# A change to a kernel

A Trainium2 kernel in raw Bass. Each change is traced through the code before it is run; then its result is given, and at the end why.

## The inputs

From the reference program:

~~~python
kernel_name = 'mk_flamingo_gated_d2_seqx_r8_9a86ac'
~~~

The reference program's inputs, by name, type and shape:

~~~text
x: float32 [4, 256, 256]
ctx_512: float32 [4, 256, 64]
g_xattn: float32 [2]
g_ffn: float32 [2]
L0_xattn_W0: float32 [8, 64, 32]
L0_xattn_a_self0: float32 [8, 32]
L0_xattn_a_neigh0: float32 [8, 32]
L0_xattn_b0: float32 [8, 32]
L0_xattn_W1: float32 [8, 256, 32]
L0_xattn_a_self1: float32 [8, 32]
L0_xattn_a_neigh1: float32 [8, 32]
L0_xattn_b1: float32 [8, 32]
L0_ffn_gate_w: float32 [704, 256]
L0_ffn_up_w: float32 [704, 256]
L0_ffn_down_w: float32 [256, 704]
L0_ffn_gate_s: float32 [704]
L0_ffn_up_s: float32 [704]
L0_ffn_down_s: float32 [256]
L1_xattn_Wq: float32 [64, 64]
L1_xattn_Wk: float32 [64, 64]
L1_xattn_gamma_raw: float32 []
L1_ffn_gate_w: float32 [8, 256]
L1_ffn_w1: float32 [8, 512, 256]
L1_ffn_w2: float32 [8, 256, 512]
L1_ffn_w3: float32 [8, 512, 256]
~~~

## The kernel

This version passes the check below. Parts that the changes do not touch are left out, as marked.

~~~python
from contextlib import ExitStack
import concourse.bass as bass
from concourse import mybir
F32, I32, U32, BF16 = mybir.dt.float32, mybir.dt.int32, mybir.dt.uint32, mybir.dt.bfloat16
ALU = mybir.AluOpType
ACT = mybir.ActivationFunctionType
AX = mybir.AxisListType
P = 128
B, N, C = 4, 256, 256
T = B * N // P
D = 64
H, FO = 8, 32
# ... lines 13 to 17 left out
E, F = 8, 512
TOPK = max(1, int(N * 0.3))
# ... lines 20 to 22 left out
SLOTS = 2 * B * N
EARLY = (0, 1, 2, 3, 4, 7, 5, 6)
LATE = (1, 2, 3, 4, 5, 6, 7, 0)
STATIC = 2 * E - 1
OVER = 14
# ... lines 28 to 34 stand in the diff
HN = HT * P
EPS = 1e-5
BIG = 1e10
LEAD, ULPS, LOGIT = 2e4, 2.0 ** -21, 2000.0
APART = (LEAD / BIG + ULPS * 17.0) ** 2
def rows(ap):
# ... lines 41 to 44 left out
    return flat.rearrange("(a n) -> a n", a=1).to_broadcast([P, n])
def build(nc, x_in, ctxT_in, g_xattn, g_ffn, gamma, w0_in, w0T_in, b0_in, w1_in, w1T_in, a_in, b1_in,
          gw_in, uw_in, dw_in, gs_in, us_in, ds_in, wq_in, wk_in, rg_in, e1_in, e3_in, e2_in,
          out, force_general=False):
    xn3_dram = nc.dram_tensor("xn3_rows", [B * N, C], F32, kind="Internal").ap()
    f_dram = [nc.dram_tensor(f"graph_rows{b}", [N, C], F32, kind="Internal").ap() for b in range(B)]
    ctx = ExitStack()
    with ctx:
        def sb(name, shape, dt=F32):
            return ctx.enter_context(nc.sbuf_tensor(name, shape, dt))
        def sem(name):
            return ctx.enter_context(nc.semaphore(name))
        PS = ctx.enter_context(nc.psum_tensor("PS", [P, 8, 512], F32))
        ident = sb("ident", [P, P])
        ident16 = sb("ident16", [P, P], BF16)
        ones = sb("ones", [P, P])
        before = sb("before", [P, P])
# ... lines 62 to 67 left out
        iota_b = sb("iota_b", [P, NL])
        iota_s = sb("iota_s", [P, SIDES * NO])
# ... lines 70 to 73 left out
        x = sb("x", [P, T, C])
        ctxT = sb("ctxT", [D, B * N])
# ... lines 76 to 78 left out
        b1 = sb("b1", [P, C])
# ... lines 80 to 88 left out
        dw = e2[:, 5 * 1024:5 * 1024 + IT * C].rearrange("p (k n) -> p k n", k=IT)
        gs = sb("gs", [P, IT])
        us = sb("us", [P, IT])
        dsr = sb("dsr", [P, C])
# ... lines 93 to 96 left out
        mask = e3[:, 7 * 1024:7 * 1024 + 2 * N].rearrange("p (t c) -> p t c", t=2)
        hot = e1[:, 2 * 1024:3 * 1024].bitcast(BF16).rearrange("p (t c) -> p t c", t=T)
        hotT = e1[:, 3 * 1024:4 * 1024].bitcast(BF16).rearrange("p (b m c) -> p b m c", b=B, m=2)
# ... lines 100 to 102 left out
        h0T = sb("h0T", [P, 2, B * N])
        chosen = sb("chosen", [P, T], BF16)
        gix = sb("gix", [P, T], U32)
# ... lines 106 to 108 left out
        zb = sb("zb", [P, HT * C])
        zc = sb("zc", [P, HT * C])
        xn = sb("xn", [P, HT, C])
# ... lines 112 to 120 left out
        sim = sb("sim", [P, T, N])
        work = sb("work", [P, 2, N])
        a2 = sb("a2", [P, T, N])
# ... lines 124 to 150 left out
        gctxT = sb("gctxT", [D, N])
        gfeat = e2[:, 4 * 1024 + 256:4 * 1024 + 256 + 2 * WX].rearrange("p (t c) -> p t c", t=2)
        gD = sb("gD", [P, 2, P])
        gEa = e2[:, 7 * 1024:7 * 1024 + 2 * N].rearrange("p (a n) -> p a n", a=2)
        gEb = e2[:, 7 * 1024 + 2 * N:8 * 1024].rearrange("p (a n) -> p a n", a=2)
# ... lines 156 to 158 left out
        gout = e1[:, 7 * 1024:7 * 1024 + 2 * C].rearrange("p (t c) -> p t c", t=2)
        sc = sb("sc", [P, T, E])
        mx8 = sb("mx8", [P, T, 8])
        ix8 = sb("ix8", [P, T, 8], U32)
# ... lines 163 to 187 left out
        ecmp = sb("ecmp", [P, SIDES * NO, E])
        which = ecmp[:, 0:16, :].rearrange("p a b -> p (a b)").rearrange("p (t n) -> p t n", t=T)
        eblk = sb("eblk", [P, SIDES * NO])
        eoff = sb("eoff", [P, SIDES * NO], I32)
# ... lines 192 to 198 left out
        spf = sb("spf", [P, 2 * T])
        RA = sb("RA", [P, 5, 2 * HT, E], BF16)
        RB = sb("RB", [P, 6, 2 * T, NL], BF16)
        PA = h0T[:, 0, 0:4 * P].bitcast(BF16).rearrange("p (t n) -> p t n", t=2 * HT)
# ... lines 203 to 214 stand in the diff
        hhT = [hT[:, 2 + q, :] for q in range(2)]
        xgT = [hT[:, 5, q * C:(q + 1) * C].rearrange("p (k n) -> p k n", k=2) for q in range(2)]
        held1, held3 = [xnT[:, m].rearrange("p k n -> p (k n)") for m in range(2)]
        held2 = zb[:, :]
# ... lines 219 to 234 left out
        pool_passed = sem("pool_passed")
# ... lines 236 to 273 left out
        feat_stored = [sem(f"feat_stored{b}") for b in range(B)]
# ... lines 275 to 307 left out
        gidx_set = sem("gidx_set")
        gathered = [sem(f"gathered{s}") for s in range(E)]
        xgT_done = sem("xgT_done")
        xgT_copied = sem("xgT_copied")
        up1_done = sem("up1_done")
        up3_done = sem("up3_done")
        silu_ready = sem("silu_ready")
# ... lines 315 to 322 stand in the diff
        y_done = sem("y_done")
        y_scaled = sem("y_scaled")
        sidx_set = sem("sidx_set")
        scattered = sem("scattered")
# ... lines 327 to 337 left out
        LIST_AT = ((2, 0), (6, C), (7, 0), (5, 0))
# ... lines 339 to 369 left out
        DVE_ORDER = [("hidden_elu", 0), ("top", 0), ("hot", 0), ("feat_elu", 0, 0), ("hidden_elu", 1), ("feat_elu", 0, 1), ("index", 0),
# ... lines 371 to 382 left out
                     ("ids", 0), ("odds", 0), ("ffn_down", 2),
# ... lines 384 to 387 left out
                     ("onehots", 1), ("gate", 3), ("odds", 1), ("ranks", 1), ("gate", 4), ("tokens", 1), ("ids", 1), ("experts", 0),
                     ("gate", 5), ("shares", 1), ("gate", 6), ("coefs", 1)]
        POOL_ORDER = [("gather_rows", 0), ("gather_rows", 1), ("norm_var", 0), ("spread", 0), ("spread", 1), ("gather_rows", 2),
# ... lines 391 to 394 left out
                      ("scatter", 0), ("scatter", 1), ("scatter", 2), ("scatter", 3), ("gather", 8), ("scatter", 4), ("gather", 9),
                      ("scatter", 5), ("gather", 10), ("scatter", 6), ("gather", 11), ("scatter", 7), ("gather", 12), ("scatter", 8),
# ... lines 397 to 403 left out
        def pairs_in_use(engine):
            engine.wait_ge(blocks_ready, 1)
            return engine.value_load(blocks[0:1, 1:2], min_val=0, max_val=OVER // 2)
        def expert_in(engine, u, side):
            return engine.value_load(eoff[0:1, bass.ds(u * SIDES + side, 1)], min_val=0, max_val=(E - 1) * 1024)
# ... lines 409 to 414 left out
        def kept_in(j):
            return j % E if j < STATIC else 1
        block = ctx.enter_context(nc.Block())
        @block.sync
        def _(sp):
# ... lines 420 to 441 left out
            for b in range(B):
# ... lines 443 to 473 left out
        def _(pool):
            done = [0]
            def own(ins):
                done[0] += 1
                ins.then_inc(pool_done, 1)
                pool.wait_ge(pool_done, done[0])
            pool.memset(ones[:, :], 1.0).then_inc(ones_ready, 1)
            pool.memset(nhalf[:, :], -0.5).then_inc(consts, 1)
            pool.memset(one8[:, :], 1.0).then_inc(consts, 1)
            own(pool.memset(ident[:, :], 0.0))
            pool.affine_select(out=ident[:, :], in_=ident[:, :], compare_op=ALU.not_equal, fill=1.0,
# ... lines 485 to 493 left out
            own(pool.iota(iota_s[:, :], [[1, SIDES * NO]], base=1 - SIDES, channel_multiplier=0, **small))
            pool.iota(iota_q[:, :], [[FEW, QUEUES]], base=P, channel_multiplier=0, **small).then_inc(consts, 1)
# ... lines 496 to 498 left out
            pool.memset(iota_c[:, 0:1], float((E - 1) * P)).then_inc(consts, 1)
            pool.iota(iota_b[:, :], [[1, NL]], base=0, channel_multiplier=0, **small).then_inc(consts, 1)
            pool.memset(Os[:, :, :, 0:HT - 1], 0.0).then_inc(consts, 1)
            for h in range(2):
                pool.iota(token[:, 0, h * 2 * HT:(h + 1) * 2 * HT], [[0, 2], [P, HT]], base=h * HT * P - PAD,
# ... lines 504 to 508 left out
            pool.tensor_copy(ident16[:, :], ident[:, :]).then_inc(consts, 1)
            pool.memset(half_power[:, :], 0.5).then_inc(consts, 1)
            pool.memset(norms[:, :], 0.0).then_inc(consts, 1)
            own(pool.iota(node[:, :], [[P, 2]], base=0, channel_multiplier=1, **small))
            pool.tensor_copy(node16[:, :], node[:, :]).then_inc(consts, 1)
            pool.wait_ge(consts, CONSTS)
# ... lines 515 to 524 stand in the diff
                pool.wait_ge(var_ready, n + 1)
                pool.tensor_tensor(rstd[:, first:first + tiles], veps[:, first:first + tiles],
                                   nhalf[:, 0:tiles], ALU.pow).then_inc(rstd_ready, 1)
            def spread(h):
                cols = slice(h * HT, (h + 1) * HT)
# ... lines 530 to 532 left out
            def gather_rows(b):
                pool.wait_ge(index_ready, b // 2 + 1)
                pool.wait_ge(feat_stored[b], 16)
                for t in range(2 * b, 2 * b + 2):
                    pool.sem_inc(pool_passed)
                    pool.indirect_dma_start(
                        out=picked[:, t, :], out_offset=None, in_=f_dram[b],
                        in_offset=bass.IndirectOffsetOnAxis(ap=gix[:, t:t + 1], axis=0),
                        bounds_check=last_node, oob_is_err=False).then_inc(row_picked[t], 16)
# ... lines 542 to 544 left out
            def gather(j):
# ... lines 546 to 551 left out
                if j >= E:
                    pool.wait_ge(xgT_done, j - E + 1)
                pool.sem_inc(pool_passed)
                pool.indirect_dma_start(
                    out=xg[j % E], out_offset=None, in_=xn3_dram[0:(HN, B * N)[h], :],
                    in_offset=bass.IndirectOffsetOnAxis(ap=ids[h][:, at:at + 1], axis=0),
                    bounds_check=(half_bound, bound)[h], oob_is_err=False).then_inc(gathered[j % E], 16)
            def scatter(j):
                h, at = place(j)
                if j == 0:
                    pool.wait_ge(out_stored[0], 16)
                    pool.wait_ge(out_stored[1], 16)
                if j == E:
                    pool.wait_ge(out_stored[2], 16)
                    pool.wait_ge(out_stored[3], 16)
                pool.wait_ge(y_scaled, j + 1)
                if j:
                    pool.wait_ge(scattered, 16 * j)
                pool.sem_inc(pool_passed)
                pool.indirect_dma_start(
                    out=out, out_offset=bass.IndirectOffsetOnAxis(ap=ids[h][:, at:at + 1], axis=0),
# ... lines 573 to 579 stand in the diff
                    out=xg[q], out_offset=None, in_=xn3_dram,
# ... lines 581 to 597 stand in the diff
                elif name == "spread":
                    spread(*at)
                elif name == "gather_rows":
                    gather_rows(*at)
                elif name == "gather":
                    gather(*at)
# ... lines 604 to 630 stand in the diff
            act.dma_start(wq[:, :], wq_in).then_inc(qk_loaded, 16)
            act.dma_start(wk[:, :], wk_in).then_inc(qk_loaded, 16)
            act.dma_start(b0[:, :], b0_in).then_inc(b0_loaded, 16)
            act.dma_start(w1T, w1T_in.rearrange("(k p) n -> p k n", p=P)).then_inc(logits_loaded, 16)
            act.dma_start(avec, a_in.rearrange("l (k p) n -> p l k n", p=P)).then_inc(logits_loaded, 16)
# ... lines 636 to 641 left out
            def mix_in(h):
                act.wait_ge(qk_done, 1)
                act.activation(mix, PS[0:D, 2, 0:D], copy).then_inc(qk_copied, 1)
            def queries(h):
                for q in range(2):
                    act.wait_ge(qk_done, q + 2)
                    act.activation(th[0:D, q, :], PS[0:D, 2 + q, :], copy).then_inc(qk_copied, 1)
            def sims(h):
                for q in range(2 * h, 2 * h + 2):
                    act.wait_ge(sim_done, q + 1)
                    act.activation(sim[:, 2 * q:2 * q + 2, :],
                                   PS[:, SIM_BANK[q], :].rearrange("p (a n) -> p a n", a=2),
                                   copy, scale=1.0 / 16.0).then_inc(sim_copied, 1)
            def weights(h):
                act.wait_ge(wa_done, 1)
                w0a, w1a = PS[0:D, 1, 0:2 * H], PS[:, 1, 2 * H:6 * H]
                act.activation(w0x[:, H * FO:WX], w0a, copy)
                act.activation(w1x[:, :, H * FO:WX], w1a.rearrange("p (k n) -> p k n", k=2), copy)
# ... lines 660 to 681 left out
            def sigmoids(h):
# ... lines 683 to 685 left out
                act.activation(half(a2, h), half(a2, h), copy, bias=1.0).then_inc(sig_ready, 1)
            def graph_hot(h):
                for b in range(2):
                    act.wait_ge(hotT_done, 2 * h + b + 1)
                    act.activation(hotT[:, 2 * h + b, :, :], PS[:, HOT_BANK[h] + b, :].rearrange("p (m n) -> p m n", m=2),
                                   copy).then_inc(hotT_copied, 1)
            def choice(h):
                act.wait_ge(choice_done, h + 1)
                act.activation(chosen[:, h * HT:(h + 1) * HT], PS[:, HOT_BANK[h], 0:HT], copy).then_inc(choice_copied, 1)
# ... lines 695 to 708 left out
            def general_path():
                with act.Fori(0, B) as b:
# ... lines 711 to 722 left out
                act.wait_ge(general, 1 + B * BATCH_STEPS)
# ... lines 724 to 728 left out
            def turn_ffn(q):
                h, at = q // 2, (q % 2) * 2 * P
                act.wait_ge(xnT_done, XT["turn_ffn", q] + 1)
                act.activation(xnT[:, h, :, at:at + 2 * P],
                               PS[:, FFN_TURN_BANK + q % 2, :].rearrange("p (k n) -> p k n", k=2), copy).then_inc(xnT_copied, 1)
            def turn_moe(p):
# ... lines 735 to 739 left out
                act.activation(xnT[:, t // HT, :, at:at + n * P], turned, copy).then_inc(xnT_copied, 1)
# ... lines 741 to 775 left out
            def copy_x_over(j, q):
                act.wait_ge(xgT_done, j + 1)
                act.activation(xgT[q], PS[:, 4, q * 256:(q + 1) * 256].rearrange("p (k n) -> p k n", k=2),
                               copy).then_inc(xgT_copied, 1)
# ... lines 780 to 790 left out
            def copy_hhT(o, q):
                act.wait_ge(hhT_done, o + 1)
                act.activation(hhT[q], PS[:, 5, :], copy).then_inc(hhT_copied, 1)
            def scale_y(j):
# ... lines 795 to 798 left out
                if j >= E:
                    act.wait_ge(scattered, 16 * (j - E + 1 if j < STATIC else 10))
                act.activation(yv[kept_in(j)], PS[:, Y_BANK, (j % 2) * C:(j % 2 + 1) * C], copy,
                               scale=coef[h][:, at:at + 1]).then_inc(y_scaled, 1)
            def scale_y_over(j, q):
# ... lines 804 to 809 stand in the diff
                         gates=gates_in, graph_check=graph_check, turn_ffn=turn_ffn, ffn_up=ffn_up, turn_moe=turn_moe)
            for name, *at in ACT_ORDER:
                if name in steps:
                    steps[name](*at)
            for j in range(7, STATIC + 1):
                silu(j)
                copy_x(j + 1)
                scale_y(j - 1)
            pairs = pairs_in_use(act)
            with act.Fori(0, pairs) as i:
                for q in range(2):
                    j = i * 2 + (STATIC + 1 + q)
                    act.wait_ge(gated, j - 1)
                    silu_over(j, q)
# ... lines 824 to 835 stand in the diff
            def own(ins):
                done[0] += 1
                ins.then_inc(dve_done, 1)
                dve.wait_ge(dve_done, done[0])
# ... lines 840 to 876 left out
            def move(n, h):
                cols = slice(h * HT, (h + 1) * HT)
                dve.wait_ge(row_counted[h], n)
                own(dve.tensor_scalar(step[:, cols], signs[:, cols], 0.5 / SLOPES[n - 1],
                                      (N / 2 - AIM) / SLOPES[n - 1], ALU.mult, ALU.add))
# ... lines 882 to 888 left out
            def below(h):
# ... lines 890 to 916 left out
                own(dve.tensor_scalar(above[:, cols], above[:, cols], -1.0, float(TOPK - 1), ALU.mult, ALU.add))
                own(dve.tensor_tensor(which[:, cols, :], iota_p[:, 0:16].unsqueeze(1).to_broadcast([P, HT, 16]),
                                      above[:, cols].unsqueeze(2).to_broadcast([P, HT, 16]), ALU.is_equal))
                own(dve.tensor_reduce(found[:, 0, cols], which[:, cols, :], AX.X, ALU.add))
                own(dve.tensor_tensor(which[:, cols, :], which[:, cols, :], top16[:, cols, :], ALU.mult))
                own(dve.tensor_reduce(bar[:, 3, cols], which[:, cols, :], AX.X, ALU.add))
                own(dve.tensor_reduce(found[:, 1, 2 * h:2 * h + 1], found[:, 0, cols], AX.X, ALU.min))
# ... lines 924 to 937 left out
            def search_in_full(h):
# ... lines 939 to 941 left out
                with dve.Fori(0, HT) as t:
                    tile = sim[:, h * HT:(h + 1) * HT, :].rearrange("p t n -> p (t n)")[:, bass.ds(t * N, N)]
# ... lines 944 to 957 left out
                    dve.tensor_copy(bar[:, 3, h * HT:(h + 1) * HT][:, bass.ds(t, 1)], top8[:, k:k + 1]).then_inc(s, 1)
# ... lines 959 to 979 left out
            def lead_check(h):
                own(dve.tensor_tensor(lead[:, :], top[:, :, 0], top[:, :, 1], ALU.subtract))
                dve.wait_ge(x_squared, 2)
                dve.tensor_scalar(far[:, :], squares[:, :], APART / C, APART * EPS, ALU.mult, ALU.add)
                own(dve.tensor_tensor(lead[:, :], lead[:, :], lead[:, :], ALU.mult))
                own(dve.tensor_tensor(apart[:, :].rearrange("p (a t) -> p a t", a=2),
                                      lead[:, :].rearrange("p (a t) -> p a t", a=2),
                                      far[:, :].unsqueeze(2).to_broadcast([P, 2, HT]), ALU.is_gt))
                own(dve.tensor_reduce(far[:, 0:1], apart[:, :], AX.X, ALU.min))
# ... lines 989 to 1000 left out
            def scale_down(h):
# ... lines 1002 to 1004 left out
                dve.tensor_tensor(dw[:, :, :], dw[:, :, :], dsr[:, :].unsqueeze(1).to_broadcast([P, IT, C]),
# ... lines 1006 to 1028 left out
            def index(h):
                cols = slice(h * HT, (h + 1) * HT)
                dve.wait_ge(composed, h + 1)
                dve.tensor_scalar(gix[:, cols], PS[:, HOT_BANK[h], 8:8 + HT], float(N - 1), None, ALU.min).then_inc(index_ready, 1)
# ... lines 1033 to 1045 left out
            def general_path():
                g = general
                dve.memset(gnm[:, :], 0.0).then_inc(g, 1)
                def heads(start, at, b):
                    with dve.Fori(0, H) as hd:
                        k = start + hd * HEAD_STEPS + at
                        dve.wait_ge(g, k)
                        for m in range(2):
                            ins = dve.tensor_scalar(gD[:, m, :], ident[:, :],
                                                    gfeat[:, m, bass.ds(hd + (H * FO + H), 1)], None, ALU.mult)
                        ins.then_inc(g, 1)
                        dve.wait_ge(g, k + 2)
                        for m in range(2):
                            ins = dve.tensor_scalar(gEa[:, m, :], PS[:, 6, 0:N],
                                                    gfeat[:, m, bass.ds(hd + H * FO, 1)], None, ALU.add)
# ... lines 1061 to 1070 left out
                        dve.tensor_reduce(gnm[:, :], gEb[:, :, :], AX.X, ALU.max, negate=True).then_inc(g, 1)
# ... lines 1072 to 1076 left out
                        for m in range(2):
                            ins = dve.tensor_scalar(gout[:, m, bass.ds(hd * FO, FO)],
# ... lines 1079 to 1081 left out
                with dve.Fori(0, B) as b:
                    start = b * BATCH_STEPS + 1
                    dve.wait_ge(g, start)
                    dve.tensor_copy(gctxT[:, :], ctxT[:, bass.ds(b * N, N)])
                    for m in range(2):
                        ins = dve.bn_stats(gstat[:, m, :], flat[:, bass.ds(b * (2 * C) + m * C, C)])
# ... lines 1088 to 1099 left out
                    for m in range(2):
                        ins = dve.tensor_scalar(mask[:, m, :], flat[:, bass.ds(b * (2 * C) + m * C, C)], gmv[:, m, 0:1],
# ... lines 1102 to 1108 left out
                    for m in range(2):
                        ins = dve.tensor_scalar(gEa[:, m, :], PS[:, 6, m * N:(m + 1) * N], b0[:, m:m + 1], 0.0,
# ... lines 1111 to 1115 left out
                    for m in range(2):
                        ins = dve.scalar_tensor_tensor(out=gout[:, m, :], in0=PS[:, 6, m * N:(m + 1) * N],
# ... lines 1118 to 1125 left out
                    dve.tensor_tensor(gout[:, :, :], gout[:, :, :], b1[:, :].unsqueeze(1).to_broadcast([P, 2, C]),
# ... lines 1127 to 1134 left out
                    xb = flat[:, bass.ds(b * (2 * C), 2 * C)]
                    dve.scalar_tensor_tensor(out=xb, in0=gEb[:, :, :].rearrange("p a c -> p (a c)"), scalar=tg[:, 0:1],
                                             in1=xb, op0=ALU.mult, op1=ALU.add).then_inc(g, 1)
                dve.wait_ge(g, 1 + B * BATCH_STEPS)
                dve.memset(tg[:, 0:1], 0.0).then_inc(g, 1)
                dve.wait_ge(g, 2 + B * BATCH_STEPS)
# ... lines 1141 to 1184 left out
            def attn_scale(p):
# ... lines 1186 to 1192 left out
                dve.sem_inc(attn_scales)
            def attn_out(p):
# ... lines 1195 to 1197 left out
                dve.scalar_tensor_tensor(out=xp, in0=z[t // HT][:, (t % HT) * C:(t % HT + n) * C],
# ... lines 1199 to 1222 left out
            def onehots(h):
                cols = slice(h * HT, (h + 1) * HT)
                own(dve.tensor_copy(idxf[:, cols, :], ix8[:, cols, 0:2]))
                for k in range(2):
                    ins = dve.tensor_tensor(O[:, h, k], iota_e[:, :].unsqueeze(1).to_broadcast([P, HT, E]),
                                            idxf[:, cols, k].unsqueeze(2).to_broadcast([P, HT, E]), ALU.is_equal)
# ... lines 1229 to 1235 left out
            def odds(h):
                cols = slice(h * HT, (h + 1) * HT)
                for k in range(2):
                    ins = dve.tensor_tensor(Dk[:, h, k], mx8[:, cols, k].unsqueeze(2).to_broadcast([P, HT, E]), sc[:, cols, :],
# ... lines 1240 to 1242 left out
            def shares(h):
# ... lines 1244 to 1248 left out
                for k in range(2):
                    ins = dve.tensor_tensor(Fk[:, h, k], mx8[:, cols, k].unsqueeze(2).to_broadcast([P, HT, E]), ab[:, h],
# ... lines 1251 to 1257 left out
                own(dve.tensor_reduce(mk[:, h], by_choice(Ek, h), AX.X, ALU.add))
# ... lines 1259 to 1264 left out
                if h == 0:
                    for n in range(3):
                        ins = dve.tensor_tensor(RA[:, 2 + n], by_choice(O, 0),
                                                parts[:, 0, n].unsqueeze(2).to_broadcast([P, 2 * HT, E]), ALU.mult)
                else:
                    for n in range(3):
                        for g in range(2):
                            cols = slice(g * 2 * HT, (g + 1) * 2 * HT)
                            ins = dve.tensor_tensor(RB[:, 3 + n, cols], RB[:, 0, cols],
                                                    parts[:, g, n].unsqueeze(2).to_broadcast([P, 2 * HT, NL]), ALU.mult)
                ins.then_inc(rh_ready, 1)
            def tokens(h):
                if h == 0:
                    for n in range(2):
                        ins = dve.tensor_tensor(RA[:, n], by_choice(O, 0),
                                                token[:, n, 0:2 * HT].unsqueeze(2).to_broadcast([P, 2 * HT, E]), ALU.mult)
                else:
                    own(dve.tensor_tensor(RB[:, 0], iota_b[:, :].unsqueeze(1).to_broadcast([P, 2 * T, NL]),
                                          sjf[:, :].unsqueeze(2).to_broadcast([P, 2 * T, NL]), ALU.is_equal))
                    for n in range(2):
                        ins = dve.tensor_tensor(RB[:, 1 + n], RB[:, 0],
                                                token[:, n, :].unsqueeze(2).to_broadcast([P, 2 * T, NL]), ALU.mult)
                ins.then_inc(rh_ready, 1)
            def places(to, at, n):
                for m in range(0, n, 4):
                    dve.tensor_tensor(to[:, m:m + 4, :], iota_p[:, :].unsqueeze(1).to_broadcast([P, 4, P]),
                                      at[:, m:m + 4].unsqueeze(2).to_broadcast([P, 4, P]), ALU.is_equal)\
# ... lines 1292 to 1296 left out
            def of_choice(a, h):
                return a[:, h, :, 0:HT].rearrange("p e t -> p t e").unsqueeze(1).to_broadcast([P, 2, HT, E])
            def ranks_early():
                read_tally(0)
                own(dve.tensor_tensor(Fk[:, 0], O[:, 0], of_choice(tally, 0), ALU.mult))
                own(dve.tensor_reduce(first_rank[:, :], by_choice(Fk, 0), AX.X, ALU.add))
                places(PA, first_rank, 2 * HT)
            def spare_slots(h):
                own(dve.tensor_scalar(cap[:, :], tally[:, 0, :, HT], float(P), None, ALU.min))
                dve.tensor_tensor(spare[:, :], tally[:, 0, :, HT], cap[:, :], ALU.subtract)
                own(dve.tensor_tensor(slot[:, 0], tally[:, 0, :, 0:HT], cap[:, :].unsqueeze(2).to_broadcast([P, E, HT]),
                                      ALU.subtract))
                own(dve.tensor_scalar(early[:, :, :], slot[:, 0], 0.0, float(2 ** 20), ALU.is_lt, ALU.mult))
                own(dve.tensor_tensor(slot[:, 0], slot[:, 0], early[:, :, :], ALU.add))
                own(dve.tensor_tensor(column[:, 0], slot[:, 0], iota_c[:, :].unsqueeze(2).to_broadcast([P, E, HT]), ALU.add))
            def ranks_late():
                read_tally(1)
                own(dve.tensor_tensor(slot[:, 1], tally[:, 1, :, 0:HT], spare[:, :].unsqueeze(2).to_broadcast([P, E, HT]), ALU.add))
                dve.tensor_tensor(column[:, 1], slot[:, 1], iota_c[:, :].unsqueeze(2).to_broadcast([P, E, HT]), ALU.add)
                own(dve.tensor_tensor(left[:, :], spare[:, :], tally[:, 1, :, HT], ALU.add))
                own(dve.tensor_tensor(nb[:, :, :], left[:, :].unsqueeze(2).to_broadcast([P, E, QUEUES]),
                                      iota_q[:, :].unsqueeze(1).to_broadcast([P, E, QUEUES]), ALU.is_gt))
                own(dve.tensor_reduce(nblk[:, :], nb[:, :, :], AX.X, ALU.add))
                own(dve.tensor_tensor_scan(incl[:, :], one8[:, :], nblk[:, :], 0.0, ALU.mult, ALU.add))
                own(dve.tensor_tensor(base[:, :], incl[:, :], nblk[:, :], ALU.subtract))
                own(dve.scalar_tensor_tensor(out=base[:, :], in0=base[:, :], scalar=float(FEW), in1=iota_w[:, :],
                                             op0=ALU.mult, op1=ALU.add))
                for g in range(2):
                    ins = dve.scalar_tensor_tensor(out=past[:, g], in0=slot[:, g], scalar=float(P),
                                                   in1=base[:, :].unsqueeze(2).to_broadcast([P, E, HT]),
# ... lines 1327 to 1333 left out
                own(dve.tensor_reduce(slf[:, :], Fk[:, :, :, :, :].rearrange("p h k t e -> p (h k t) e"), AX.X, ALU.add))
# ... lines 1335 to 1345 left out
            def take_ids(h):
                n = (E, NL)[h]
                bank, col = LIST_AT[2 * h]
                got = PS[:, bank, col:col + 2 * n]
                dve.wait_ge(list_done, 2 * h + 1)
# ... lines 1351 to 1357 stand in the diff
                got = PS[:, bank, col:col + 3 * n]
                dve.wait_ge(list_done, 2 * h + 2)
                own(dve.tensor_copy(coef[h][:, :], got[:, 0:n]))
                own(dve.tensor_tensor(coef[h][:, :], coef[h][:, :], got[:, n:2 * n], ALU.add))
                dve.tensor_tensor(coef[h][:, :], coef[h][:, :], got[:, 2 * n:3 * n], ALU.add).then_inc(coef_ready, 1)
            def experts(h):
                own(dve.tensor_tensor(ecmp[:, :, :], iota_s[:, :].unsqueeze(2).to_broadcast([P, SIDES * NO, E]),
                                      incl[:, :].unsqueeze(1).to_broadcast([P, SIDES * NO, E]), ALU.is_gt))
                own(dve.tensor_reduce(eblk[:, :], ecmp[:, :, :], AX.X, ALU.add))
                dve.tensor_scalar(eoff[:, :], eblk[:, :], float(E - 1), 1024.0, ALU.min, ALU.mult).then_inc(eoff_ready, 1)
                own(dve.tensor_scalar(blocks[:, 0:1], incl[:, E - 1:E], float(2 * SIDES - 1), None, ALU.add))
# ... lines 1369 to 1377 left out
            steps = dict(onehots=onehots, odds=odds, shares=shares, tokens=tokens, ranks=ranks, spare=spare_slots, ids=take_ids,
# ... lines 1379 to 1381 left out
                         norm_ffn=norm_ffn, ffn_up=ffn_up, ffn_down=ffn_down, attn_stats=attn_stats, attn=attn, moe_stats=moe_stats, norm_moe=norm_moe,
                         choices=choices)
            for stage in DVE_ORDER:
                name, *at = stage
# ... lines 1386 to 1399 stand in the diff
            hold(held1, e1, first, w1_held)
            hold(held3, e3, first, w3_held)
            dve.tensor_copy(held2, e2[:, 0:1024]).then_inc(w2_held, 1)
            gate(STATIC)
            with dve.Fori(0, pairs) as i:
# ... lines 1405 to 1419 stand in the diff
                for _ in range(n):
                    pe.matmul(PS[:, bank, 0:P], ones[:, :], ones[:, :], start=True, stop=True)
            def stay_warm(n, bank):
                open_clock_gate(n, bank)
# ... lines 1424 to 1431 left out
            def sims(h):
                pe.wait_ge(qk_copied, 3)
                pe.wait_ge(token_ready, 2)
                for t in range(h * HT, (h + 1) * HT):
                    b = t // 2
                    mm = pe.matmul(PS[:, SIM_BANK[b], (t % 2) * N:(t % 2 + 1) * N],
                                   th[0:D, t // HT, (t % HT) * P:(t % HT + 1) * P],
                                   ctxT[:, b * N:(b + 1) * N], start=True, stop=True)
# ... lines 1440 to 1457 left out
            def graph_feat(h, p):
# ... lines 1459 to 1461 left out
                for i in range(2):
                    t = h * HT + 2 * p + i
                    to = PS[:, FEAT_BANK[h] + p, i * C:(i + 1) * C]
                    pe.matmul(to, first_row[:, :], b1[:, :], start=True, stop=False)
                    for k in range(2):
                        mm = pe.matmul(to, h0T[:, k, t * P:(t + 1) * P], w1x[:, k, 0:C], start=False, stop=(k == 1))
# ... lines 1468 to 1492 left out
            def general_path():
                g = general
                def heads(start, at):
                    with pe.Fori(0, H) as hd:
                        k = start + hd * HEAD_STEPS + at
                        pe.wait_ge(g, k + 1)
                        for m in range(2):
                            mm = pe.matmul(PS[:, 6, m * P:(m + 1) * P], ones[:, :], gD[:, m, :], start=True, stop=True)
                        mm.then_inc(g, 1)
                        pe.wait_ge(g, k + 8)
                        for m in range(2):
                            for n in range(2):
                                mm = pe.transpose(PS[:, 7, m * 256 + n * P:m * 256 + (n + 1) * P],
                                                  gEa[:, n, m * P:(m + 1) * P], ident[:, :])
                        mm.then_inc(g, 1)
                        pe.wait_ge(g, k + 10)
                        for n in range(2):
                            for m in range(2):
                                mm = pe.matmul(PS[:, 6, n * FO:(n + 1) * FO], gEb[:, m, n * P:(n + 1) * P],
                                               gfeat[:, m, bass.ds(hd * FO, FO)], start=(m == 0), stop=(m == 1))
                        mm.then_inc(g, 1)
                with pe.Fori(0, B) as b:
# ... lines 1515 to 1523 left out
                    for m in range(2):
                        for n in range(2):
                            mm = pe.transpose(PS[:, 6, m * 256 + n * P:m * 256 + (n + 1) * P],
                                              gout[:, n, m * P:(m + 1) * P], ident[:, :])
# ... lines 1528 to 1535 left out
                pe.wait_ge(g, 1 + B * BATCH_STEPS)
            def graph_flag(h):
# ... lines 1538 to 1541 left out
                pe.matmul(PS[:, FLAG_BANK, FLAG_AT:FLAG_AT + 6], ones[:, :], norms[:, :], start=True, stop=True)\
# ... lines 1543 to 1548 left out
            def turn_ffn(q):
# ... lines 1550 to 1553 left out
                for i in range(2):
                    for k in range(2):
                        mm = pe.transpose(PS[:, FFN_TURN_BANK + q % 2, (2 * k + i) * P:(2 * k + i + 1) * P],
                                          xn[:, 2 * (q % 2) + i, k * P:(k + 1) * P], ident[:, :])
# ... lines 1558 to 1587 left out
            def lost(h):
# ... lines 1589 to 1592 left out
                pe.matmul(PS[:, 6, 0:1], ones[:, :], found[:, 1, 2 * h + 1:2 * h + 2], start=True, stop=True)\
                  .then_inc(lost_counted, 1)
            def kept(h):
# ... lines 1596 to 1599 left out
                for b in range(2):
                    for m in range(2):
                        for n in range(2):
                            mm = pe.transpose(PS[:, KEPT_BANK + b, m * 256 + n * P:m * 256 + (n + 1) * P],
                                              a2[:, h * HT + 2 * b + n, m * P:(m + 1) * P], ident[:, :])
                mm.then_inc(a2T_done, 1)
            def turn_moe(p):
                t, n = PARTS[p]
                pe.wait_ge(xn_ready, XT["turn_moe", p] + 1)
                for i in range(n):
                    for k in range(2):
                        bank, at = TURN_BANK[p], (k * n + i) * P
                        mm = pe.transpose(PS[:, bank, at:at + P], xn[:, t % HT + i, k * P:(k + 1) * P], ident[:, :])
# ... lines 1613 to 1623 left out
            def count(h):
# ... lines 1625 to 1630 left out
                for s in range(HT):
                    mm = pe.matmul(to[:, :, 0:HT], before[:, :] if s == 0 else ones[:, :], Os[:, h, :, HT - 1 - s:2 * HT - 1 - s],
                                   start=(s == 0), stop=(s == HT - 1))
                for t in range(HT):
                    mm = pe.matmul(to[:, :, HT], ones[:, :], Os[:, h, :, HT - 1 + t], start=(t == 0), stop=(t == HT - 1))
                mm.then_inc(count_done, 1)
            def block_list(v):
                h, what = v // 2, v % 2
                n_tokens, n_blocks = (2 * HT, 2 * T)[h], (E, NL)[h]
# ... lines 1640 to 1656 left out
            def turn_x_over(j, q, s, gathers):
                pe.wait_ge(gathered[s], gathers)
                for k in range(2):
                    mm = pe.transpose(PS[:, 4, q * 256 + k * P:q * 256 + (k + 1) * P], xg[s][:, k * P:(k + 1) * P],
                                      ident[:, :])
                mm.then_inc(xgT_done, 1)
# ... lines 1663 to 1684 left out
            def down(j):
# ... lines 1686 to 1689 left out
                if j >= 1:
                    pe.wait_ge(y_scaled, j)
                for f in range(F // P):
                    mm = pe.matmul(PS[:, Y_BANK, q * C:(q + 1) * C], hh[q][:, f * P:(f + 1) * P],
                                   W2[expert_of(j)][:, f * C:(f + 1) * C], start=(f == 0), stop=(f == F // P - 1))
                mm.then_inc(y_done, 1)
            def side(n):
                return slice(n * FEW, (n + 1) * FEW)
# ... lines 1698 to 1702 left out
            def up_over(w, held, bank, q, at, ready):
                for k in range(2):
                    for n in range(SIDES):
                        mm = pe.matmul(PS[side(n), bank + q, :], xgT[q][:, k, side(n)],
                                       held[:, k * F:(k + 1) * F] if n else w[:, bass.ds(at + k * F, F)],
                                       start=(k == 0), stop=(k == 1))
                mm.then_inc(ready, 1)
            def turn_h_over(j, q):
                pe.wait_ge(gated, j + 1)
                for k in range(4):
                    mm = pe.transpose(PS[:, 5, k * P:(k + 1) * P], hh[q][:, k * P:(k + 1) * P], ident[:, :])
                mm.then_inc(hhT_done, 1)
            def down_over(o, q, at):
                pe.wait_ge(hhT_copied, o + 1)
                pe.wait_ge(w2_held, o + 1)
                pe.wait_ge(y_scaled, o + STATIC)
                for k in range(4):
                    for n in range(SIDES):
                        mm = pe.matmul(PS[side(n), Y_BANK, q * C:(q + 1) * C], hhT[q][:, k * P + n * FEW:k * P + (n + 1) * FEW],
# ... lines 1722 to 1727 stand in the diff
                         turn_moe=turn_moe, router=router)
            pe.wait_ge(ones_ready, 1)
            open_clock_gate(WARM_UP, 7)
            pe.wait_ge(consts, CONSTS)
# ... lines 1732 to 1734 left out
            for j in range(7, STATIC):
# ... lines 1736 to 1743 left out
            pe.wait_ge(xgT_copied, STATIC + 1)
            pe.wait_ge(gated, STATIC - 1)
            up_whole(W1[0], 0, 1, up1_done)
            turn_x_over(STATIC + 1, 0, 0, 16 * 3)
            up_whole(W3[0], 2, 1, up3_done)
            down(STATIC - 1)
            pairs = pairs_in_use(pe)
            with pe.Fori(0, pairs) as i:
                for q in range(2):
                    v = i * 2 + q
                    j = v + (STATIC + 1)
                    at = expert_in(pe, v + 1, 0)
                    pe.wait_ge(xgT_copied, v + (STATIC + 2))
                    pe.wait_ge(gated, v + STATIC)
                    pe.wait_ge(w1_held, v + 1)
# ... lines 1759 to 1770 stand in the diff
    import concourse.bacc as bacc
    from concourse.bass_utils import run_bass_kernel_spmd as run
    i = {k: np.asarray(v) for k, v in inputs.items()}
    full = FULL * P
    def columns(v, at):
        last = np.zeros(P, v.dtype)
        last[at:at + TAIL] = v[full:]
        return np.concatenate([v[:full], last]).reshape(IT, P).T
# ... lines 1779 to 1787 left out
    arrays = {
        "x_in": i["x"].reshape(B * N, C),
        "ctxT_in": i["ctx_512"].reshape(B * N, D).T,
# ... lines 1791 to 1794 left out
        "w1_in": i["L0_xattn_W1"].transpose(1, 0, 2).reshape(C, H * FO),
        "w1T_in": i["L0_xattn_W1"].transpose(0, 2, 1).reshape(H * FO, C),
# ... lines 1797 to 1808 left out
    args.append(nc.dram_tensor(_OUT, [B * N, C], F32, kind="ExternalOutput").ap())
    build(nc, *args)
    r = run(nc, [arrays], core_ids=[0])
    return r.results[0][_OUT].reshape(B, N, C)
~~~

## The check

Each version is built for the chip and then run in the instruction-level simulator with its race detector on. The run must end, and the outputs must be finite and agree with the reference within bounds. A version can fail by a data race, a semaphore race, a deadlock, NaN or inf, wrong values, a read of memory that it has not written, or a refusal by the build. The simulator fills memory that was never written with NaN and refuses most reads of bytes that still belong to an earlier tile. The race detector takes semaphore waits and drains, with what follows from them, as order. Queue order serves between TensorE's matmuls and transposes, except in the row-tile case below; on another engine it does not order a compute instruction's write after an earlier compute instruction's read, whatever the distance. It also counts as data races, when nothing orders them, two engines on one PSUM bank and 32-partition quadrant, reads included; two matmuls from different row tiles of one tiling mode into one bank and quadrant; and two Pool instructions in which different Q7 cores both read or both write the same 16 partitions, the cores being counted from each operand's start partition. A wait on an engine's compute instruction covers its earlier compute instructions. Most reads of SBUF or PSUM bytes last written under another tensor's name are refused, padding included.

## Change 1, to the kernel above

~~~diff
--- before.py
+++ after.py
@@ -28,7 +28,7 @@
 FEW = P // 2
 SIDES = P // FEW
 QUEUES = (B * N - P) // FEW - 2
-NO = OVER + 3
+NO = OVER + 2
 NL = E + NO
 PAD = 4096
 HT = T // 2
@@ -203,12 +203,16 @@
         PB = h0T[:, 1, :].bitcast(BF16).rearrange("p (t n) -> p t n", t=2 * T)
         ids = [sb("ids_early", [P, E], U32), sb("ids_late", [P, NL], U32)]
         rest_ids = [sb("rest_early", [P, E]), sb("rest_late", [P, NL])]
-        ids_exact = sb("ids_exact", [P, NL])
-        ids_side = [sb(f"ids_side{n}", [P, NL], U32) for n in range(SIDES)]
-        side_pad = sb("side_pad", [P, SIDES])
+        row_ids = sb("row_ids", [P, NL])
+        safe_ids = sb("safe_ids", [P, NL], U32)
+        side_pad = sb("side_pad", [P, 1])
+        own_id = sb("own_id", [P, 2])
+        twice = sb("twice", [P, 1])
+        diag = sb("diag", [P, P])
+        same = sb("same", [P, P])
         coef = [sb("coef_early", [P, E]), sb("coef_late", [P, NL])]
         gidx = [sb(f"gidx{q}", [P, 1], U32) for q in range(2)]
-        sidx = [[sb(f"sidx{q}{n}", [P, 1], U32) for n in range(SIDES)] for q in range(2)]
+        sidx = [sb(f"sidx{q}", [P, 1], U32) for q in range(2)]
         xg = [sim[:, s, :] for s in range(E)]
         yv = [a2[:, s, :] for s in range(E)]
         hh = [hT[:, q, :] for q in range(2)]
@@ -315,8 +319,15 @@
         gated = sem("gated")
         hhT_done = sem("hhT_done")
         w1_held = sem("w1_held")
-        sides_ready = sem("sides_ready")
-        ids_split = sem("ids_split")
+        side_ready = sem("side_ready")
+        safe_ready = sem("safe_ready")
+        diag_ready = sem("diag_ready")
+        ids_spread = sem("ids_spread")
+        id_taken = sem("id_taken")
+        twice_ready = sem("twice_ready")
+        same_ready = sem("same_ready")
+        y_joined = sem("y_joined")
+        joined_ready = sem("joined_ready")
         w3_held = sem("w3_held")
         w2_held = sem("w2_held")
         hhT_copied = sem("hhT_copied")
@@ -515,10 +526,9 @@
             bound = pool.to_reg(B * N - 1)
             half_bound = pool.to_reg(HN - 1)
             last_node = pool.to_reg(N - 1)
-            for n in range(SIDES):
-                own(pool.memset(side_pad[n * FEW:(n + 1) * FEW, n:n + 1], 0.0))
-                ins = own(pool.memset(side_pad[(1 - n) * FEW:(2 - n) * FEW, n:n + 1], float(PAD)))
-            pool.sem_inc(sides_ready)
+            own(pool.memset(side_pad[0:FEW, :], 0.0))
+            own(pool.memset(side_pad[FEW:P, :], float(PAD)))
+            pool.sem_inc(side_ready)
             def deviations(name, i):
                 n = LN[name, i]
                 first, tiles = PARTS[i] if name in ("attn_stats", "moe_stats") else (i * HT, HT)
@@ -573,7 +583,7 @@
                     in_=yv[kept_in(j)], in_offset=None,
                     bounds_check=bound, oob_is_err=False, compute_op=ALU.add).then_inc(scattered, 16)
             def gather_over(v, q):
-                pool.tensor_copy(gidx[q][:, :], ids[1][:, bass.ds(v + E, 1)]).then_inc(gidx_set, 1)
+                pool.tensor_copy(gidx[q][:, :], safe_ids[:, bass.ds(v + E, 1)]).then_inc(gidx_set, 1)
                 pool.wait_ge(gidx_set, v + 1)
                 pool.sem_inc(pool_passed)
                 pool.indirect_dma_start(
@@ -581,17 +591,14 @@
                     in_offset=bass.IndirectOffsetOnAxis(ap=gidx[q][:, 0:1], axis=0),
                     bounds_check=bound, oob_is_err=False).then_inc(gathered[q], 16)
             def scatter_over(v, q):
-                for n in range(SIDES):
-                    pool.tensor_copy(sidx[q][n][:, :], ids_side[n][:, bass.ds(v + E, 1)]).then_inc(sidx_set, 1)
-                pool.wait_ge(sidx_set, v * 2 + 2)
-                pool.wait_ge(y_scaled, v + (STATIC + 2))
-                for n in range(SIDES):
-                    pool.wait_ge(scattered, v * 32 + 16 * (STATIC + 1 + n))
-                    pool.sem_inc(pool_passed)
-                    pool.indirect_dma_start(
-                        out=out, out_offset=bass.IndirectOffsetOnAxis(ap=sidx[q][n][:, 0:1], axis=0),
-                        in_=yv[q], in_offset=None,
-                        bounds_check=bound, oob_is_err=False, compute_op=ALU.add).then_inc(scattered, 16)
+                pool.wait_ge(sidx_set, v + 2)
+                pool.wait_ge(joined_ready, v + 2)
+                pool.wait_ge(scattered, v * 16 + 16 * (STATIC + 1))
+                pool.sem_inc(pool_passed)
+                pool.indirect_dma_start(
+                    out=out, out_offset=bass.IndirectOffsetOnAxis(ap=sidx[q][:, 0:1], axis=0),
+                    in_=yv[q], in_offset=None,
+                    bounds_check=bound, oob_is_err=False, compute_op=ALU.add).then_inc(scattered, 16)
             for name, *at in POOL_ORDER:
                 if (name, *at) in LN:
                     deviations(name, *at)
@@ -604,27 +611,24 @@
                 elif name == "scatter":
                     scatter(*at)
             gather(STATIC)
+            pool.wait_ge(safe_ready, 1)
             for v in range(2):
                 pool.wait_ge(xgT_done, E + v + 1)
                 gather_over(v, v)
             for j in range(E + 1, STATIC):
                 scatter(j)
-            pool.wait_ge(xgT_done, STATIC + 2)
-            pool.wait_ge(gathered[0], 16 * 3)
-            gather_over(2, 0)
-            scatter(STATIC)
-            pool.wait_ge(ids_split, 1)
             pairs = pairs_in_use(pool)
             with pool.Fori(0, pairs) as i:
                 for q in range(2):
                     v = i * 2 + q
-                    pool.wait_ge(xgT_done, v + (STATIC + 3))
-                    pool.wait_ge(gathered[1 - q], i * 16 + 16 * (3 + q))
-                    gather_over(v + 3, 1 - q)
-                    scatter_over(v, q)
-            pool.wait_ge(scattered, pairs * 64 + 16 * (STATIC + 1))
+                    pool.wait_ge(xgT_done, v + (STATIC + 2))
+                    pool.wait_ge(gathered[q], i * 16 + 16 * 3)
+                    gather_over(v + 2, q)
+                    scatter_over(v - 1, 1 - q)
+            scatter_over(pairs * 2 - 1, 1)
+            pool.wait_ge(scattered, pairs * 32 + 16 * (STATIC + 1))
             for q in range(2):
-                pool.wait_ge(gathered[q], pairs * 16 + 16 * (4 - q))
+                pool.wait_ge(gathered[q], pairs * 16 + 16 * 3)
         @block.scalar
         def _(act):
             copy = ACT.Copy
@@ -804,6 +808,9 @@
                 act.wait_ge(y_done, j + 1)
                 act.activation(yv[q], PS[:, Y_BANK, q * C:(q + 1) * C], copy, scale=coef[1][:, bass.ds(j - E, 1)])\
                    .then_inc(y_scaled, 1)
+            def copy_joined(o, q):
+                act.wait_ge(y_joined, o + 1)
+                act.activation(yv[q], PS[:, 7, C:2 * C], copy).then_inc(joined_ready, 1)
             steps = dict(mix=mix_in, queries=queries, sims=sims, count=count, weights=weights, sigmoids=sigmoids,
                          sum_x=sum_x, sum_ctx=sum_ctx, sum_hidden=sum_hidden, hot=graph_hot, choice=choice,
                          hidden=hidden, feat=graph_feat, attn_scale=attn_scale, norm_moe=norm_moe, odds=odds, copy_x=copy_x, silu=silu, scale_y=scale_y,
@@ -824,12 +831,14 @@
                     copy_hhT(i * 2 + q, 1 - q)
                     act.wait_ge(up3_done, j)
                     copy_x_over(j + 1, 1 - q)
-                    act.wait_ge(scattered, i * 64 + 32 * q + 16 * (STATIC - 3))
+                    act.wait_ge(scattered, i * 32 + 16 * (STATIC + q - 1))
                     scale_y_over(j - 1, 1 - q)
+                    copy_joined(i * 2 + q, 1 - q)
             copy_hhT(pairs * 2, 1)
             last = pairs * 2 + STATIC
-            act.wait_ge(scattered, pairs * 64 + 16 * (STATIC - 3))
+            act.wait_ge(scattered, pairs * 32 + 16 * (STATIC - 1))
             scale_y_over(last, 1)
+            copy_joined(pairs * 2, 1)
         @block.vector
         def _(dve):
             done = [0]
@@ -1351,7 +1360,8 @@
                 own(dve.tensor_scalar(rest_ids[h][:, :], got[:, 0:n], float(PAD), None, ALU.add))
                 dve.tensor_tensor(ids[h][:, :], rest_ids[h][:, :], got[:, n:2 * n], ALU.add).then_inc(list_ready, 1)
                 if h:
-                    own(dve.tensor_tensor(ids_exact[:, :], rest_ids[h][:, :], got[:, n:2 * n], ALU.add))
+                    own(dve.tensor_tensor(row_ids[:, :], rest_ids[h][:, :], got[:, n:2 * n], ALU.add))
+                    dve.tensor_scalar(safe_ids[:, :], row_ids[:, :], float(B * N - 1), None, ALU.min).then_inc(safe_ready, 1)
             def coefs(h):
                 n = (E, NL)[h]
                 bank, col = LIST_AT[2 * h + 1]
@@ -1386,14 +1396,24 @@
                 if name in steps:
                     steps[name](*at)
                 search(FILL.get(stage, 0))
-            dve.wait_ge(sides_ready, 1)
-            for n in range(SIDES):
-                ins = dve.tensor_tensor(ids_side[n][:, :], ids_exact[:, :], side_pad[:, n:n + 1].to_broadcast([P, NL]), ALU.add)
-            ins.then_inc(ids_split, 1)
             def hold(to, w, at, ready):
                 dve.tensor_copy(to, w[:, bass.ds(at, 1024)]).then_inc(ready, 1)
+            def spread_ids(o, q):
+                dve.tensor_copy(own_id[:, q:q + 1], row_ids[:, bass.ds(o + (E - 1), 1)]).then_inc(id_taken, 1)
+                dve.wait_ge(id_taken, o + 1)
+                dve.tensor_scalar(diag[:, :], ident[:, :], own_id[:, q:q + 1], None, ALU.mult).then_inc(diag_ready, 1)
+            def same_ids(o, q):
+                dve.wait_ge(ids_spread, o + 1)
+                dve.tensor_scalar(same[:, :], PS[:, 7, 0:P], own_id[:, q:q + 1], None, ALU.is_equal).then_inc(same_ready, 1)
+                dve.wait_ge(same_ready, o + 1)
+                dve.tensor_reduce(twice[:, :], same[:, 0:FEW], AX.X, ALU.add).then_inc(twice_ready, 1)
+                dve.wait_ge(twice_ready, o + 1)
+                dve.wait_ge(scattered, o * 16 + 16 * (STATIC - 1))
+                dve.scalar_tensor_tensor(out=sidx[q][:, :], in0=twice[:, :], scalar=side_pad[:, 0:1], in1=own_id[:, q:q + 1],
+                                         op0=ALU.mult, op1=ALU.add).then_inc(sidx_set, 1)
             for j in range(7, STATIC):
                 gate(j)
+            dve.wait_ge(side_ready, 1)
             pairs = pairs_in_use(dve)
             dve.wait_ge(eoff_ready, 1)
             first = expert_in(dve, 1, 1)
@@ -1405,15 +1425,19 @@
                 for q in range(2):
                     v = i * 2 + q
                     j = v + (STATIC + 1)
+                    spread_ids(v, 1 - q)
                     here = expert_in(dve, v + 1, 1)
                     ahead = expert_in(dve, v + 2, 1)
                     dve.wait_ge(up1_done, j + 1)
                     hold(held1, e1, ahead, w1_held)
+                    same_ids(v, 1 - q)
                     dve.wait_ge(y_done, j - 1)
                     gate_block(j, q)
                     hold(held3, e3, ahead, w3_held)
                     dve.wait_ge(y_done, j)
                     hold(held2, e2, here, w2_held)
+            spread_ids(pairs * 2, 1)
+            same_ids(pairs * 2, 1)
         @block.tensor
         def _(pe):
             def open_clock_gate(n, bank):
@@ -1722,6 +1746,13 @@
                                        held2[:, k * C:(k + 1) * C] if n else e2[:, bass.ds(at + k * C, C)],
                                        start=(k == 0), stop=(k == 3))
                 mm.then_inc(y_done, 1)
+            def spread_ids(o):
+                pe.wait_ge(diag_ready, o + 1)
+                pe.matmul(PS[:, 7, 0:P], ones[:, :], diag[:, :], start=True, stop=True).then_inc(ids_spread, 1)
+            def join(o, q):
+                pe.wait_ge(same_ready, o + 1)
+                pe.wait_ge(y_scaled, o + (STATIC + 1))
+                pe.matmul(PS[:, 7, C:2 * C], same[:, :], yv[q], start=True, stop=True).then_inc(y_joined, 1)
             steps = dict(count=count, list=block_list, turn_x=turn_x, up1=up1, up3=up3, down=down, mix=mix_weights, queries=queries, sims=sims, weights=weights, hidden=hidden, feat=graph_feat,
                          hot=graph_hot, choice=choice, compose=compose, stay_warm=stay_warm,
                          flag=graph_flag, graph_check=graph_check, turn_ffn=turn_ffn, ffn_up=ffn_up, ffn_down=ffn_down, lost=lost, kept=kept,
@@ -1759,12 +1790,16 @@
                     up_over(e1, held1, 0, q, at, up1_done)
                     turn_h_over(v + STATIC, 1 - q)
                     turn_x_over(j + 1, 1 - q, 1 - q, i * 16 + 16 * (3 + q))
+                    spread_ids(v)
+                    last = expert_in(pe, v, 0)
+                    down_over(v, 1 - q, last)
                     pe.wait_ge(w3_held, v + 1)
                     up_over(e3, held3, 2, q, at, up3_done)
-                    last = expert_in(pe, v, 0)
-                    down_over(v, 1 - q, last)
+                    join(v, 1 - q)
             turn_h_over(pairs * 2 + STATIC, 1)
+            spread_ids(pairs * 2)
             down_over(pairs * 2, 1, expert_in(pe, pairs * 2, 0))
+            join(pairs * 2, 1)
 _OUT = "out_0_dram"
 def kernel(**inputs):
     import numpy as np
~~~

### Trace

1. Hunks in order.
- `NO = OVER + 2`: 16, so `NL` = 24. It shapes `ids_late`, `rest_late`, `coef_late`, `RB`, `ecmp`, `eoff`.
- New SBUF: `row_ids`, `safe_ids`, `side_pad` [P,1], `own_id`, `twice`, `diag`, `same`; `sidx` is one per `q`.
- New semaphores: `side_ready`, `safe_ready`, `diag_ready`, `ids_spread`, `id_taken`, `twice_ready`, `same_ready`, `y_joined`, `joined_ready`.
- Pool: `side_pad` memsets, gather from `safe_ids`, one scatter per over block, new loop counts.
- ACT: `copy_joined` reads `PS[:, 7, C:2 * C]`; new `scattered` thresholds.
- DVE: `safe_ids`, `spread_ids`, `same_ids`.
- PE: `spread_ids` into `PS[:, 7, 0:P]`, `join` into `PS[:, 7, C:2 * C]`; `down_over` moved ahead of `up_over(e3...)`.

2. Index bounds. `pairs` ≤ 7, so `v` ≤ 13. `gather_over(v + 2)` reads column 15 + 8 = 23 of 24. `spread_ids(o)` reads `row_ids` column o + 7, at most 21. `expert_in(dve, v + 2, 1)` reads column 31 of 32. All fit.

3. Meaning of the join. `ones` against `diag` gives PS[m, n] = id[n], and `same` is 1 where ids agree. It is symmetric, so it serves as lhsT. Rows 64 to 127 get `twice * PAD + id`, out of bounds when the first side holds the same token; otherwise their own id. The joined row then holds both contributions. Padding ids of 4096 match each other; does that carry NaN? Over blocks now gather clamped ids from `safe_ids`, so stale rows are avoided, and pad ids stay out of bounds for the scatter. Block 15 still gathers with `ids[1]` into `xg[7]`, a slice of `sim`, which `sims` has written. No fault in the arithmetic.

4. Pool counts. Static scatters 0 to 14 give 240. `scatter_over(-1, 1)` waits `scattered` ≥ -16 + 256 = 240, `sidx_set` ≥ 1 and `joined_ready` ≥ 1. The last, `scatter_over(pairs * 2 - 1, 1)`, waits 32·pairs + 240, which 15 + 2·pairs earlier scatters give. The final wait, 32·pairs + 256, matches. `gathered[0]` holds gathers 0, 8 and over 0, which is 48; the loop waits 48, 64, and so on. PE at v=1 wants `gathered[0]` ≥ 64, from over 2, issued in Pool trip 0. These meet.

5. Buffer reuse. `sidx[q]` at o was last used by the scatter of block o - 2, which is scatter number 14 + o; DVE waits `o * 16 + 224`, exactly that. ACT's `i * 32 + 16 * (STATIC + q - 1)` is v·16 + 224, the same scatter, before `yv[1 - q]` is rewritten. `diag` at o is rewritten after `ids_spread` ≥ o. `same` at o is rewritten after `ids_spread` ≥ o + 1, whose matmul follows `join(o - 1)` on PE, so the wait covers that read. The later `id_taken` waits cover the earlier DVE reads of `own_id` and `twice`. These close.

6. Deadlock? PE trip 0 runs `up_over(e1)`, then `spread_ids(0)` on DVE's first `diag_ready`. DVE holds w1, then `same_ids(0)` needs `ids_spread` 1 and 14 scatters, both reachable. `down_over(0)` needs `hhT_copied` 1, `w2_held` 1 and `y_scaled` 15, from work already possible. `join(0)` needs `y_scaled` 16, from ACT trip 0 after `y_done` 16. At v=1 the scattered need is 15, from static scatters. No cycle appears.

7. Bank 7 within one trip. PE `spread_ids(v)` writes, DVE reads it into `same`, and `join` waits `same_ready` ≥ v + 1. PE against that DVE read closes. ACT reads the joined half after `y_joined` ≥ v + 1. PE against ACT on the forward edge closes too.

8. Bank 7 across trips. Does PE's `spread_ids(v)` for v ≥ 1 come after ACT's `copy_joined(v - 1)`? Both touch bank 7 on all four quadrants, in different columns. The Trainium skill's PSUM page says a different address in the same bank and quadrant still collides. Take v=1. The ACT read is `act.activation(yv[q], PS[:, 7, C:2 * C], copy).then_inc(joined_ready, 1)` for o=0. Only `scatter_over` on Pool waits on `joined_ready`. The other paths:
- PE waits `xgT_copied` ≥ 18: that is ACT trip 0's `copy_x_over(17)`, before `copy_joined(0)` in ACT's order.
- `gated` ≥ 16 for the up, and 17 in `turn_h_over(16)`: DVE trip 0, which can depend on ACT's silu of block 16, also ahead of `copy_joined(0)`.
- `w1_held` ≥ 2: DVE's hold in trip 0.
- `join(0)` waited `y_scaled` ≥ 16: `scale_y_over(15)`, just before the copy.
- `turn_x_over(18, 0, 0, 64)`: the gather of over 2, issued before `scatter_over(-1)` on Pool; it does not carry `joined_ready` 1.
- `diag_ready` ≥ 2: DVE after trip 0, whose printed waits are `ids_spread` 1, `scattered` 224, `y_done` 15 and 16. None needs `joined_ready`.

9. Is there a longer path through `scattered`? Scatter number 16 is the first that needs `joined_ready` ≥ 1. DVE before `spread_ids(1)` has waited for only 14. For general v it has waited for 13 + v, while joined copy v - 1 is tied to scatter 15 + v. The gap never closes. Body lines of `silu_over` and `gate_block` are left out, but ACT's silu for the next block sits after `copy_joined` while PE's `spread_ids(v)` does not wait on that block's gating.

10. Same question for readers. DVE's `tensor_scalar(same..., PS[:, 7, 0:P]...)` in `same_ids(1)` follows PE's spread only, so it too is unordered with ACT's read of bank 7. The tail has the same shape: `spread_ids(pairs * 2)` follows `turn_h_over`, with no wait for `copy_joined(pairs * 2 - 1)`. The fault needs a `spread_ids(v)` with v ≥ 1. The mean load per expert is 2048 / 8 = 256 slots, right at two whole blocks, so any imbalance gives overflow blocks.

11. Weighing. Indices, scatter counts, reuse of `sidx`, `yv`, `same` and `diag`, and the waiting order hold. What fails is the backward edge on bank 7: PE's next id spread (and DVE's read of it) against ACT's copy of the previous joined block. It should first be met at v=1, as a PSUM bank conflict reported as a data race.

Verdict before the run: it fails with a data race (chance of passing: 10 in 100).

### Result

The version failed with a data race.

~~~text
PsumBankConflict: PSUM bank conflict (core 0): PE WRITE(PS) and the earlier Activation READ(PS) both use PSUM bank 7, partitions 0-31, and nothing orders them: the earlier instruction is Activation instruction #156 and engine PE is only synchronized with Activation instructions through #155.
Prior Instruction I-906 : ACT Activation wait:S[y_joined]>=R[Activation_tmp_881] out=[dt.float32@a2_set+256:[[2048, 128], [1, 256]]] in=[dt.float32@PS_set+3840:[[4096, 128], [1, 256]], 0, 1, 0] func=ActivationFunctionType.Copy  update:S[joined_ready]++1
Current Instruction I-3561 :  PE Matmult wait:S[diag_ready]>=R[PE_tmp_3515] out=[dt.float32@PS_set+3584:[[4096, 128], [1, 128]]] in=[dt.float32@diag_set:[[128, 128], [1, 128]], dt.float32@ones_set:[[128, 128], [1, 128]]] start_tensor_calc=True stop_tensor_calc=True tile_size=(128, 128) tile_position=(0, 0)  update:S[ids_spread]++1
~~~

## Trying a fix

Step 8 found it: Activation #156 is `copy_joined` reading `PS[:, 7, C:2 * C]` and raising `joined_ready`; I-3561 is PE's next `spread_ids`, covered only through #155. PE must wait for `joined_ready` at o, which also orders the DVE reader of step 10 through `ids_spread`.

~~~diff
--- before.py
+++ after.py
@@ -1748,4 +1748,5 @@
                 mm.then_inc(y_done, 1)
             def spread_ids(o):
+                pe.wait_ge(joined_ready, o)
                 pe.wait_ge(diag_ready, o + 1)
                 pe.matmul(PS[:, 7, 0:P], ones[:, :], diag[:, :], start=True, stop=True).then_inc(ids_spread, 1)
~~~

At o the wait covers copies 0 to o - 1, and PE issued `join(o - 1)` before it, so Activation can reach that copy without PE's next spread and no cycle forms. At o = 0 it passes at once; the tail call is covered too. DVE's read follows through `ids_spread`. The remaining risk is a second fault behind this one, in wrong values or in a left-out line. Chance of passing: 82 in 100.

The patched version passed the check.

The run confirms that the wait closes the reported conflict and that no second fault shows in the simulator; no run of the patched version on a chip is shown. The patch cures the fault: the two accesses need an order, and the wait gives it. It gives up the overlap of PE's next id spread with ACT's joined copy. No part of the change is lost.

## Why change 1 failed

The deciding rule stands on the Trainium skill's PSUM page: two engines on one bank and quadrant need an order, even at different columns. Before the change no printed line of the over loop named bank 7, so this pair did not exist there.

A chip is exposed too. The same page says that the hardware does not arbitrate: it raises `PSUM_COLLISION`, and colliding reads mostly get wrong data. Whether the accesses overlap in a given chip run is not shown.

The trace in hindsight. Steps 8 and 9 decided it, and recounted, their counts of `y_scaled` and `scattered` hold. Two entries in step 8 are inexact: the 16th `gated` count comes from `gate(STATIC)` before the loop, not from DVE trip 0, and the list of DVE's printed waits leaves out `up1_done` ≥ 17 and DVE's waits on its own `id_taken`, `same_ready` and `twice_ready`. None of these carries `joined_ready`, so the conclusion stands.

Step 10's view that overflow pairs occur leaned on the input's load. The failing run settles that the loop ran: `a2_set+256` is `yv[1]`, which `copy_joined` writes at even `o`, while the tail's spread follows a copy into `yv[0]`. That v=1 is the trip is likely, as the message names no trip. Steps 8 and 9 rested on bodies partly left out, and the message bears out that no edge was hidden there.

To carry over. When a loop gains accesses by two engines to one PSUM bank and quadrant, reads included and whatever the columns, trace the backward edge too: the next trip's first access must be ordered after the other engine's last one, by a wait on that access, on a later compute instruction or drain of that engine, or on something that follows from either. A wait on the instruction just before it does not serve.
